# Four chained conditional layers (masked mixture, LoRA, routed MoE, gated expert) as one hand-synchronised four-queue kernel with split fp32r matmuls

A Trainium2 kernel in raw Bass, reviewed for correctness before it was run.

## The reference

~~~python
import numpy as np
import jax
import jax.numpy as jnp
def _softmax(x, axis=-1):
    return jax.nn.softmax(x, axis=axis)
def _gelu(x):
    return jax.nn.gelu(x, approximate=True)
def _silu(x):
    return jax.nn.silu(x)
def _sigmoid(x):
    return jax.nn.sigmoid(x)
def _layernorm(x, axis=-1, eps=1e-05):
    m = jnp.mean(x, axis=axis, keepdims=True)
    v = jnp.var(x, axis=axis, keepdims=True)
    return (x - m) / jnp.sqrt(v + eps)
def _scatter_add(tgt, idx, src, axis=0):
    return tgt.at[idx].add(src)
def _segment_sum(src, seg, n):
    return jax.ops.segment_sum(src, seg, n)
kernel_name = 'mk_cond_resid_d4_seqx_r8_8c8696'
def setup_inputs(seed: int=0):
    np.random.seed(seed)
    _w = jnp.asarray
    def _rec_inputs():
        import jax
        import jax.numpy as jnp
        _rk = jax.random.key(seed)
        x = 7.22e-05 + 1 * jax.random.normal(jax.random.fold_in(_rk, 1), (8, 256, 128), jnp.float32)
        _lenS = 256 - jax.random.randint(jax.random.fold_in(_rk, 7), (8,), 0, max(1, 256 // 4) + 1, jnp.int32)
        _lenS2 = 256 - jax.random.randint(jax.random.fold_in(_rk, 8), (8,), 0, max(1, 256 // 4) + 1, jnp.int32)
        cond_8 = jax.random.uniform(jax.random.fold_in(_rk, 11), (8, 8), jnp.float32, 0.0, 0.999837)
        return (x, cond_8)
    x, cond_8 = _rec_inputs()
    def _L0_cond_setup():
        import jax, jax.numpy as jnp
        import numpy as np
        key = jax.random.key(seed)
        k1, k2, k3, k4, k5 = jax.random.split(key, 5)
        B, N, T, O, G = (32, 32, 128, 128, 8)
        x = jax.random.normal(k1, (B, N, T), dtype=jnp.float32)
        y = jax.random.uniform(k2, (B, G), dtype=jnp.float32)
        weight = jax.random.normal(k3, (G, O, T), dtype=jnp.float32) * (1.0 / np.sqrt(T))
        mask = jax.random.uniform(k4, (O, T), dtype=jnp.float32)
        bias = jax.random.normal(k5, (O,), dtype=jnp.float32)
        return {'x': x, 'y': y, 'weight': weight, 'mask': mask, 'bias': bias}
    _L0_cond_all = _L0_cond_setup()
    _L0_cond_in = {k: v for k, v in _L0_cond_all.items() if k in ('weight', 'mask', 'bias')}
    del _L0_cond_all
    def _L1_cond_setup():
        import jax, jax.numpy as jnp
        import numpy as np
        R = 16
        ALPHA = 32.0
        SCALING = ALPHA / R
        key = jax.random.key(seed)
        ks = jax.random.split(key, 6)
        B, T, C, O, E = (16, 1500, 128, 128, 8)
        x = jax.random.normal(ks[0], (B, T, C), dtype=jnp.float32)
        w = jax.random.uniform(ks[1], (B, E), dtype=jnp.float32)
        W_base = jax.random.normal(ks[2], (O, C), dtype=jnp.float32) * 0.02
        b_base = jax.random.normal(ks[3], (O,), dtype=jnp.float32) * 0.02
        As = jax.random.normal(ks[4], (E, R, C), dtype=jnp.float32) * 0.02
        Bs = jax.random.normal(ks[5], (E, O, R), dtype=jnp.float32) * 0.02
        return {'x': x, 'w': w, 'W_base': W_base, 'b_base': b_base, 'As': As, 'Bs': Bs}
    _L1_cond_all = _L1_cond_setup()
    _L1_cond_in = {k: v for k, v in _L1_cond_all.items() if k in ('W_base', 'b_base', 'As', 'Bs')}
    del _L1_cond_all
    def _L2_cond_setup():
        import jax, jax.numpy as jnp
        import numpy as np
        TOP_K = 2
        NUM_MOE_LAYERS = 12
        def _gemma_mlp(x, gate_w, up_w, down_w):
            g = jnp.einsum('bsh,hi->bsi', x, gate_w)
            u = jnp.einsum('bsh,hi->bsi', x, up_w)
            return jnp.einsum('bsi,ih->bsh', jax.nn.gelu(g, approximate=True) * u, down_w)
        key = jax.random.key(seed)
        ks = jax.random.split(key, 8)
        B, S, H, I, E = (32, 32, 128, 512, 8)
        std = 0.02
        return {'x': jax.random.normal(ks[0], (B, S, H), jnp.float32), 'router_logits': jax.random.normal(ks[1], (B, E), jnp.float32), 'skill_gate': jax.random.normal(ks[2], (E, H, I), jnp.float32) * std, 'skill_up': jax.random.normal(ks[3], (E, H, I), jnp.float32) * std, 'skill_down': jax.random.normal(ks[4], (E, I, H), jnp.float32) * std, 'shared_gate': jax.random.normal(ks[5], (H, I), jnp.float32) * std, 'shared_up': jax.random.normal(ks[6], (H, I), jnp.float32) * std, 'shared_down': jax.random.normal(ks[7], (I, H), jnp.float32) * std}
    _L2_cond_all = _L2_cond_setup()
    _L2_cond_in = {k: v for k, v in _L2_cond_all.items() if k in ('skill_gate', 'skill_up', 'skill_down', 'shared_gate', 'shared_up', 'shared_down')}
    del _L2_cond_all
    def _L3_cond_setup():
        import jax, jax.numpy as jnp
        import numpy as np
        B, S, D = (16, 256, 128)
        E, H = (8, 256)
        key = jax.random.key(seed)
        ks = jax.random.split(key, 8)
        scale = 0.02
        x = jax.random.normal(ks[0], (B, S, D), dtype=jnp.float32)
        opcode_onehot = jax.random.uniform(ks[1], (B, E), dtype=jnp.float32)
        W_up = jax.random.normal(ks[2], (E, H, D), dtype=jnp.float32) * scale
        b_up = jnp.zeros((E, H), dtype=jnp.float32)
        W_gate = jax.random.normal(ks[3], (E, H, D), dtype=jnp.float32) * scale
        b_gate = jnp.zeros((E, H), dtype=jnp.float32)
        W_down = jax.random.normal(ks[4], (E, D, H), dtype=jnp.float32) * scale
        b_down = jnp.zeros((E, D), dtype=jnp.float32)
        return {'x': x, 'opcode_onehot': opcode_onehot, 'W_up': W_up, 'b_up': b_up, 'W_gate': W_gate, 'b_gate': b_gate, 'W_down': W_down, 'b_down': b_down}
    _L3_cond_all = _L3_cond_setup()
    _L3_cond_in = {k: v for k, v in _L3_cond_all.items() if k in ('W_up', 'b_up', 'W_gate', 'b_gate', 'W_down', 'b_down')}
    del _L3_cond_all
    return {'x': x, 'cond_8': cond_8, 'L0_cond_weight': _L0_cond_in['weight'], 'L0_cond_mask': _L0_cond_in['mask'], 'L0_cond_bias': _L0_cond_in['bias'], 'L1_cond_W_base': _L1_cond_in['W_base'], 'L1_cond_b_base': _L1_cond_in['b_base'], 'L1_cond_As': _L1_cond_in['As'], 'L1_cond_Bs': _L1_cond_in['Bs'], 'L2_cond_skill_gate': _L2_cond_in['skill_gate'], 'L2_cond_skill_up': _L2_cond_in['skill_up'], 'L2_cond_skill_down': _L2_cond_in['skill_down'], 'L2_cond_shared_gate': _L2_cond_in['shared_gate'], 'L2_cond_shared_up': _L2_cond_in['shared_up'], 'L2_cond_shared_down': _L2_cond_in['shared_down'], 'L3_cond_W_up': _L3_cond_in['W_up'], 'L3_cond_b_up': _L3_cond_in['b_up'], 'L3_cond_W_gate': _L3_cond_in['W_gate'], 'L3_cond_b_gate': _L3_cond_in['b_gate'], 'L3_cond_W_down': _L3_cond_in['W_down'], 'L3_cond_b_down': _L3_cond_in['b_down']}
def reference(x, cond_8, L0_cond_weight, L0_cond_mask, L0_cond_bias, L1_cond_W_base, L1_cond_b_base, L1_cond_As, L1_cond_Bs, L2_cond_skill_gate, L2_cond_skill_up, L2_cond_skill_down, L2_cond_shared_gate, L2_cond_shared_up, L2_cond_shared_down, L3_cond_W_up, L3_cond_b_up, L3_cond_W_gate, L3_cond_b_gate, L3_cond_W_down, L3_cond_b_down):
    import jax
    import jax.numpy as jnp
    def _L0_cond_ref(x, y, weight, mask, bias):
        import jax, jax.numpy as jnp
        import numpy as np
        masked_w = weight * mask[None, :, :]
        w_bot = jnp.einsum('bg,got->bot', y, masked_w)
        return jnp.einsum('bnt,bot->bno', x, w_bot) + bias
    def _L1_cond_ref(x, w, W_base, b_base, As, Bs):
        import jax, jax.numpy as jnp
        import numpy as np
        R = 16
        ALPHA = 32.0
        SCALING = ALPHA / R
        out = jnp.einsum('btc,oc->bto', x, W_base) + b_base
        h = jnp.einsum('btc,erc->bter', x, As)
        lora = jnp.einsum('bter,eor,be->bto', h, Bs, w)
        return out + lora * SCALING
    def _L2_cond_ref(x, router_logits, skill_gate, skill_up, skill_down, shared_gate, shared_up, shared_down):
        import jax, jax.numpy as jnp
        import numpy as np
        TOP_K = 2
        NUM_MOE_LAYERS = 12
        def _gemma_mlp(x, gate_w, up_w, down_w):
            g = jnp.einsum('bsh,hi->bsi', x, gate_w)
            u = jnp.einsum('bsh,hi->bsi', x, up_w)
            return jnp.einsum('bsi,ih->bsh', jax.nn.gelu(g, approximate=True) * u, down_w)
        B = x.shape[0]
        E = skill_gate.shape[0]
        rw = jax.nn.softmax(router_logits.astype(jnp.float32), axis=-1)
        w, sel = jax.lax.top_k(rw, TOP_K)
        w = w / w.sum(axis=-1, keepdims=True)
        w = w.astype(x.dtype)
        scale = 1.0 / NUM_MOE_LAYERS
        w = scale * w + (1.0 - scale) * jax.lax.stop_gradient(w)
        dense_w = jnp.zeros((B, E), x.dtype).at[jnp.arange(B)[:, None], sel].add(w)
        def step(acc, params):
            g, u, d, we = params
            return (acc + we[:, None, None] * _gemma_mlp(x, g, u, d), None)
        out, _ = jax.lax.scan(step, jnp.zeros_like(x), (skill_gate, skill_up, skill_down, dense_w.T))
        out = out + _gemma_mlp(x, shared_gate, shared_up, shared_down)
        return out
    def _L3_cond_ref(x, opcode_onehot, W_up, b_up, W_gate, b_gate, W_down, b_down):
        import jax, jax.numpy as jnp
        import numpy as np
        B, S, D = (16, 256, 128)
        E, H = (8, 256)
        expert = jnp.argmax(opcode_onehot, axis=-1)
        wu, bu = (W_up[expert], b_up[expert])
        wg, bg = (W_gate[expert], b_gate[expert])
        wd, bd = (W_down[expert], b_down[expert])
        up = jnp.einsum('bsd,bhd->bsh', x, wu) + bu[:, None, :]
        gate = jnp.einsum('bsd,bhd->bsh', x, wg) + bg[:, None, :]
        hidden = jax.nn.silu(up) * gate
        out = jnp.einsum('bsh,bdh->bsd', hidden, wd) + bd[:, None, :]
        return out
    x = x + _L0_cond_ref(x, cond_8, L0_cond_weight, L0_cond_mask, L0_cond_bias)
    x = x + _L1_cond_ref(x, cond_8, L1_cond_W_base, L1_cond_b_base, L1_cond_As, L1_cond_Bs)
    x = x + _L2_cond_ref(x, cond_8, L2_cond_skill_gate, L2_cond_skill_up, L2_cond_skill_down, L2_cond_shared_gate, L2_cond_shared_up, L2_cond_shared_down)
    x = x + _L3_cond_ref(x, cond_8, L3_cond_W_up, L3_cond_b_up, L3_cond_W_gate, L3_cond_b_gate, L3_cond_W_down, L3_cond_b_down)
    return x
_drawn_inputs = setup_inputs
def setup_inputs(seed=0):
    import zlib
    import numpy as np
    out = dict(_drawn_inputs(seed))
    spreads = {'L3_cond_b_up': (0.0, 0.8), 'L3_cond_b_gate': (0.0, 0.8), 'L3_cond_b_down': (0.0, 0.322)}
    factors = {'L1_cond_b_base': 4.871,
     'L2_cond_skill_gate': 3.502,
     'L2_cond_skill_up': 3.439,
     'L2_cond_skill_down': 3.378,
     'L3_cond_W_up': 3.686,
     'L3_cond_W_gate': 3.691,
     'L3_cond_W_down': 3.583,
     'L2_cond_shared_gate': 2.737,
     'L2_cond_shared_down': 2.678}
    for name, (base, spread) in spreads.items():
        noise = np.random.default_rng([zlib.crc32(name.encode()), seed]).standard_normal(out[name].shape)
        drawn = base * np.exp(spread * noise) if base else spread * noise
        out[name] = jnp.asarray(drawn.astype(out[name].dtype))
    for name, factor in factors.items():
        out[name] = (out[name] * factor).astype(out[name].dtype)
    return out
~~~

## The kernel

A first version; none has passed the check yet.

The kernel folds the first two linear layers into one 128×128 matrix per batch. It then runs the shared MLP, the top-2 experts and the argmax-expert MLP as a pipeline of 56 units over TensorE, ScalarE and VectorE. All expert weights stay in SBUF, and a slab-offset table computed on chip selects which ones to round into four rotating slots. Each fp32r product is taken as hi·hi + lo·hi + hi·lo to keep near-fp32 accuracy. Every ordering is an explicit counting semaphore, indexed by unit number so that the same formulas serve static code and `Fori` loops.

~~~python
from contextlib import ExitStack
import numpy as np
import concourse.bass as bass
from concourse import mybir
F32 = mybir.dt.float32
F32R = mybir.dt.float32r
I32 = mybir.dt.int32
ALU = mybir.AluOpType
ACT = mybir.ActivationFunctionType
AX_X = mybir.AxisListType.X
P = 128
B, S, D = 8, 256, 128
E = 8
RANK = 16
LORA_SCALE = 32.0 / RANK
I_MOE = 512
H_L3 = 256
TOKENS = B * S
PAIR = 2 * S
PAIRS = B // 2
SLAB = 3 * 256
SLAB_GU = 512
HALVES = I_MOE // 256
SLABS_EXPERTS = E * HALVES
SLABS_L3 = E
SHARED_AT = (SLABS_EXPERTS + SLABS_L3) * SLAB
SLABS = SLABS_EXPERTS + SLABS_L3 + HALVES
MOE_LAYER_SCALE = 1.0 / 12
TBLK = D // RANK
UNITS_SHARED = PAIRS * 4
UNITS_ROUTED = B * 4
PREPS = UNITS_ROUTED + B
R0 = UNITS_SHARED
T0 = UNITS_SHARED + UNITS_ROUTED
W_SLOTS = 4
DMA = 16
C_BLOCK = 0
C_DELTA = C_BLOCK + E
C_RANK = C_DELTA + RANK
C_IDENT = C_RANK + E
C_COLS = C_IDENT + P
def build(nc, xT, cond, consts, w_l0, lin, vecs, slabs, outT):
    with ExitStack() as ctx:
        def sb(name, shape, dt=F32):
            return ctx.enter_context(nc.sbuf_tensor(name, shape, dt))
        def bank(name):
            return ctx.enter_context(nc.psum_tensor(name, [P, 512], F32))
        def sem(name):
            return ctx.enter_context(nc.semaphore(name))
        w_all = sb("w_all", [P, SLABS * SLAB])
        x_in = sb("x_in", [P, TOKENS])
        cond_sb = sb("cond_sb", [P, B, E])
        const_sb = sb("const_sb", [P, C_COLS])
        w_l0_sb = sb("w_l0_sb", [P, TBLK, P])
        lin_sb = sb("lin_sb", [P, 4, P])
        vec_sb = sb("vec_sb", [P, 2 + 5 * E])
        block_of = const_sb[:, C_BLOCK:C_BLOCK + E]
        delta = const_sb[:, C_DELTA:C_DELTA + RANK]
        rank_e = const_sb[:, C_RANK:C_RANK + E]
        ident = const_sb[:, C_IDENT:C_IDENT + P]
        mask, lora_a, lora_bT, w_baseT = (lin_sb[:, k, :] for k in range(4))
        bias_l0, bias_l1 = vec_sb[:, 0:1], vec_sb[:, 1:2]
        bias_l3 = vec_sb[:, 2:].rearrange("p (k e) -> p k e", e=E)
        cond_blk = sb("cond_blk", [P, B, E])
        cond_row = sb("cond_row", [P, B])
        y_diag = sb("y_diag", [P, B, RANK])
        lora_bw = sb("lora_bw", [P, B, P])
        base_i = sb("base_i", [P, P])
        w0_b = sb("w0_b", [P, B, P])
        r1_b = sb("r1_b", [P, B, P])
        m_b = sb("m_b", [P, B, P])
        c_b = sb("c_b", [P, B])
        x_res = sb("x_res", [P, TOKENS])
        x_hi = sb("x_hi", [P, TOKENS], F32R)
        x_lo = sb("x_lo", [P, TOKENS], F32R)
        top1 = sb("top1", [P, B])
        shifted = sb("shifted", [P, B, E])
        expd = sb("expd", [P, B, E])
        exp_sum = sb("exp_sum", [P, B])
        probs = sb("probs", [P, B, E])
        hit = sb("hit", [P, 2, B, E])
        key = sb("key", [P, B, E])
        first = sb("first", [P, 2, B])
        one_hot = sb("one_hot", [P, 2, B, E])
        rest = sb("rest", [P, B, E])
        top2 = sb("top2", [P, B])
        picked = sb("picked", [P, 2, B, E])
        w_pick = sb("w_pick", [P, 2, B])
        w_sum = sb("w_sum", [P, B])
        w_norm = sb("w_norm", [P, 2, B])
        w_part = sb("w_part", [P, 2, B])
        w_route = sb("w_route", [P, 2 * B])
        slab_at = sb("slab_at", [1, PREPS], I32)
        bias_prod = sb("bias_prod", [P, 5, B, E])
        bias_b = sb("bias_b", [P, 5, B])
        sh_hi = sb("sh_hi", [P, HALVES * SLAB], F32R)
        sh_lo = sb("sh_lo", [P, HALVES * SLAB], F32R)
        w_hi = sb("w_hi", [P, W_SLOTS, SLAB], F32R)
        w_lo = sb("w_lo", [P, W_SLOTS, SLAB], F32R)
        h_act = sb("h_act", [P, 2, 512])
        h_full = sb("h_full", [P, 2, 512])
        h_hi = sb("h_hi", [P, 2, 512], F32R)
        h_lo = sb("h_lo", [P, 2, 512], F32R)
        gate_ps = [bank("gate0"), bank("gate1")]
        up_ps = [bank("up0"), bank("up1")]
        acc_ps = [bank("acc0"), bank("acc1")]
        spare = [bank("spare0"), bank("spare1")]
        d_small, d_lin, d_x, d_shared, d_experts, d_l3 = (
            sem(n) for n in ("d_small", "d_lin", "d_x", "d_shared", "d_experts", "d_l3"))
        d_out = sem("d_out")
        dve_step = sem("dve_step")
        y_ready, bw_ready = sem("y_ready"), sem("bw_ready")
        w0_sum, lora_sum = sem("w0_sum"), sem("lora_sum")
        w0_ready, r1_ready = sem("w0_ready"), sem("r1_ready")
        m_sum, m_ready = sem("m_sum"), sem("m_ready")
        c_sum, c_ready = sem("c_sum"), sem("c_ready")
        x2_sum, x2_ready, x2_hi, x2_lo = sem("x2_sum"), sem("x2_ready"), sem("x2_hi"), sem("x2_lo")
        shift_ready, exp_ready, table_ready = sem("shift_ready"), sem("exp_ready"), sem("table_ready")
        sh_hi_ready, sh_lo_ready = sem("sh_hi_ready"), sem("sh_lo_ready")
        gate_ready, up_ready = sem("gate_ready"), sem("up_ready")
        act_done, prod_done = sem("act_done"), sem("prod_done")
        h_hi_done, h_lo_done = sem("h_hi_done"), sem("h_lo_done")
        down_done, acc_read = sem("down_done"), sem("acc_read")
        gu_hi_done, gu_lo_done = sem("gu_hi_done"), sem("gu_lo_done")
        wd_hi_done, wd_lo_done = sem("wd_hi_done"), sem("wd_lo_done")
        x3_hi, x3_lo = sem("x3_hi"), sem("x3_lo")
        block = ctx.enter_context(nc.Block())
        def rows(ap, b):
            return ap.unsqueeze(1).to_broadcast([P, b, ap.shape[-1]])
        @block.sync
        def _(sp):
            sp.dma_start(cond_sb[:, :, :], cond.unsqueeze(0).to_broadcast([P, B, E])).then_inc(d_small, DMA)
            sp.dma_start(const_sb[:, :], consts).then_inc(d_small, DMA)
            sp.dma_start(vec_sb[:, :], vecs).then_inc(d_small, DMA)
            sp.dma_start(w_l0_sb[:, :, :], w_l0).then_inc(d_lin, DMA)
            sp.dma_start(lin_sb[:, :, :], lin).then_inc(d_lin, DMA)
            sp.dma_start(x_in[:, :], xT).then_inc(d_x, DMA)
            sp.dma_start(w_all[:, SHARED_AT:], slabs[:, SHARED_AT:]).then_inc(d_shared, DMA)
            for e in range(E):
                at = slice(e * HALVES * SLAB, (e + 1) * HALVES * SLAB)
                sp.dma_start(w_all[:, at], slabs[:, at]).then_inc(d_experts, DMA)
            for e in range(0, E, 2):
                at = slice((SLABS_EXPERTS + e) * SLAB, (SLABS_EXPERTS + e + 2) * SLAB)
                sp.dma_start(w_all[:, at], slabs[:, at]).then_inc(d_l3, DMA)
            for b in range(B):
                sp.wait_ge(acc_read, PAIRS + B + b + 1)
                sp.dma_start(outT[:, b * S:(b + 1) * S], x_in[:, b * S:(b + 1) * S]).then_inc(d_out, DMA)
            sp.wait_ge(d_out, B * DMA)
        @block.tensor
        def _(pe):
            def mm(out, lhsT, rhs, start, stop):
                return nc.tensor.matmul(out, lhsT, rhs, start=start, stop=stop)
            def split_product(out, a_hi, a_lo, b_hi, b_lo, start=True, stop=True):
                mm(out, a_hi, b_hi, start, False)
                mm(out, a_lo, b_hi, False, False)
                return mm(out, a_hi, b_lo, False, stop)
            pe.wait_ge(y_ready, 1)
            pe.wait_ge(d_lin, 2 * DMA)
            for k in range(TBLK):
                at = (k % 4) * P
                last = mm(spare[k // 4][:, at:at + P], w_l0_sb[:, k, :],
                          y_diag[:].rearrange("p b t -> p (b t)"), True, True)
                if k % 4 == 3:
                    last.then_inc(w0_sum, 1)
            pe.wait_ge(bw_ready, 1)
            for k in range(2):
                mm(gate_ps[k][:], lora_a, lora_bw[:, 4 * k:4 * k + 4, :].rearrange("p b o -> p (b o)"),
                   True, True).then_inc(lora_sum, 1)
            for k in range(2):
                pe.wait_ge(w0_ready, 2)
                pe.wait_ge(r1_ready, k + 1)
                for b in range(4 * k, 4 * k + 4):
                    at = (b % 4) * P
                    last = mm(up_ps[k][:, at:at + P], w0_b[:, b, :], r1_b[:, b, :], True, True)
                last.then_inc(m_sum, 1)
            for b in range(B):
                last = mm(acc_ps[1][:, b:b + 1], r1_b[:, b, :], bias_l0, True, True)
            last.then_inc(c_sum, 1)
            x2_banks = [acc_ps[0], spare[0], spare[1], acc_ps[0]]
            pe.wait_ge(d_x, DMA)
            for p in range(PAIRS):
                pe.wait_ge(m_ready, p // 2 + 1)
                if p == 3:
                    pe.wait_ge(x2_ready, 1)
                for k in range(2):
                    b = 2 * p + k
                    last = mm(x2_banks[p][:, k * S:(k + 1) * S], m_b[:, b, :],
                              x_in[:, b * S:(b + 1) * S], True, True)
                last.then_inc(x2_sum, 1)
            def banks_free(u, first_use):
                if not first_use:
                    pe.wait_ge(act_done, u - 1)
                    pe.wait_ge(prod_done, u - 1)
            def shared_up(p, c, first_use=False):
                u = 4 * p + c
                banks_free(u, first_use)
                at = (c // 2) * SLAB + (c % 2) * P
                tok = bass.ds(p * PAIR, PAIR)
                for out, off, done in ((gate_ps[c % 2], 0, gate_ready), (up_ps[c % 2], 256, up_ready)):
                    w = slice(at + off, at + off + P)
                    split_product(out[:], sh_hi[:, w], sh_lo[:, w], x_hi[:, tok], x_lo[:, tok]).then_inc(done, 1)
            def hidden_split(u):
                pe.wait_ge(h_hi_done, u + 1)
                pe.wait_ge(h_lo_done, u + 1)
            def shared_down(p, c, first_use=False):
                u = 4 * p + c
                hidden_split(u)
                if c == 0 and not first_use:
                    pe.wait_ge(acc_read, p)
                at = (c // 2) * SLAB + SLAB_GU + (c % 2) * P
                w = slice(at, at + P)
                split_product(acc_ps[0][:], sh_hi[:, w], sh_lo[:, w], h_hi[:, c % 2, :], h_lo[:, c % 2, :],
                              c == 0, c == 3).then_inc(down_done, 1)
            def slab_up(u, q, slot, b):
                banks_free(u, False)
                pe.wait_ge(gu_hi_done, q + 1)
                pe.wait_ge(gu_lo_done, q + 1)
                tok = bass.ds(b * S, S)
                for out, off, done in ((gate_ps[slot % 2], 0, gate_ready), (up_ps[slot % 2], 256, up_ready)):
                    for c in range(2):
                        w = slice(off + c * P, off + (c + 1) * P)
                        last = split_product(out[:, c * S:(c + 1) * S], w_hi[:, slot, w], w_lo[:, slot, w],
                                             x_hi[:, tok], x_lo[:, tok])
                    last.then_inc(done, 1)
            def slab_down(u, q, slot, acc, start, stop):
                hidden_split(u)
                pe.wait_ge(wd_hi_done, q + 1)
                pe.wait_ge(wd_lo_done, q + 1)
                for c in range(2):
                    w = slice(SLAB_GU + c * P, SLAB_GU + (c + 1) * P)
                    h = slice(c * S, (c + 1) * S)
                    last = split_product(acc[:, 0:S], w_hi[:, slot, w], w_lo[:, slot, w],
                                         h_hi[:, slot % 2, h], h_lo[:, slot % 2, h],
                                         start and c == 0, stop and c == 1)
                last.then_inc(down_done, 1)
            def routed_down(b, j):
                if j == 0:
                    pe.wait_ge(acc_read, PAIRS + b)
                slab_down(R0 + 4 * b + j, 4 * b + j, j, acc_ps[0], j == 0, j == 3)
            pe.wait_ge(sh_hi_ready, HALVES)
            pe.wait_ge(sh_lo_ready, HALVES)
            pe.wait_ge(x2_hi, PAIRS)
            pe.wait_ge(x2_lo, PAIRS)
            for c in range(4):
                shared_up(0, c, first_use=c < 2)
                if c >= 2:
                    shared_down(0, c - 2, first_use=True)
            with pe.Fori(1, PAIRS) as p:
                for c in range(4):
                    shared_up(p, c)
                    shared_down(p if c >= 2 else p - 1, (c + 2) % 4)
            for j in range(4):
                slab_up(R0 + j, j, j, 0)
                if j < 2:
                    shared_down(PAIRS - 1, j + 2)
                else:
                    routed_down(0, j - 2)
            with pe.Fori(1, B) as b:
                for j in range(4):
                    slab_up(R0 + 4 * b + j, 4 * b + j, j, b)
                    routed_down(b if j >= 2 else b - 1, (j + 2) % 4)
            def l3_down(t):
                pe.wait_ge(acc_read, PAIRS + B + t - 1 if t else PAIRS + B)
                slab_down(T0 + t, UNITS_ROUTED + t, t % 4, acc_ps[t % 2], True, True)
            for t in range(B):
                pe.wait_ge(x3_hi, t + 1)
                pe.wait_ge(x3_lo, t + 1)
                slab_up(T0 + t, UNITS_ROUTED + t, t % 4, t)
                if t < 2:
                    routed_down(B - 1, t + 2)
                else:
                    l3_down(t - 2)
            l3_down(B - 2)
            l3_down(B - 1)
        @block.scalar
        def _(act):
            act.wait_ge(shift_ready, 1)
            nc.scalar.activation(expd[:], shifted[:], ACT.Exp).then_inc(exp_ready, 1)
            act.wait_ge(d_shared, DMA)
            for k in range(HALVES):
                at = slice(k * SLAB, (k + 1) * SLAB)
                nc.scalar.activation(sh_hi[:, at], w_all[:, SHARED_AT + k * SLAB:SHARED_AT + (k + 1) * SLAB],
                                     ACT.Copy).then_inc(sh_hi_ready, 1)
            for p in range(PAIRS):
                act.wait_ge(x2_ready, p + 1)
                at = slice(p * PAIR, (p + 1) * PAIR)
                nc.scalar.activation(x_hi[:, at], x_res[:, at], ACT.Copy).then_inc(x2_hi, 1)
            def gelu(u, k):
                act.wait_ge(gate_ready, u + 1)
                if not (isinstance(u, int) and u < 2):
                    act.wait_ge(prod_done, u - 1)
                nc.scalar.activation(h_act[:, k, :], gate_ps[k][:], ACT.Gelu_apprx_tanh).then_inc(act_done, 1)
            def round_h(u, k):
                act.wait_ge(prod_done, u + 1)
                if not (isinstance(u, int) and u < 2):
                    act.wait_ge(down_done, u - 1)
                nc.scalar.activation(h_hi[:, k, :], h_full[:, k, :], ACT.Copy).then_inc(h_hi_done, 1)
            def round_gate_up(q):
                slot = q % 4 if isinstance(q, int) else q[1]
                q = q if isinstance(q, int) else q[0]
                at = act.value_load(slab_at[0:1, bass.ds(q, 1)], min_val=0, max_val=SHARED_AT - SLAB)
                if not (isinstance(q, int) and q < 4):
                    act.wait_ge(up_ready, q + R0 - 3)
                nc.scalar.activation(w_hi[:, slot, 0:SLAB_GU], w_all[:, bass.ds(at, SLAB_GU)],
                                     ACT.Copy).then_inc(gu_hi_done, 1)
            def round_down(q):
                slot = q % 4 if isinstance(q, int) else q[1]
                q = q if isinstance(q, int) else q[0]
                at = act.value_load(slab_at[0:1, bass.ds(q, 1)], min_val=0, max_val=SHARED_AT - SLAB)
                if not (isinstance(q, int) and q < 4):
                    act.wait_ge(down_done, q + R0 - 3)
                nc.scalar.activation(w_hi[:, slot, SLAB_GU:], w_all[:, bass.ds(at + SLAB_GU, SLAB - SLAB_GU)],
                                     ACT.Copy).then_inc(wd_hi_done, 1)
            def round_x3(b):
                act.wait_ge(acc_read, PAIRS + b + 1)
                at = bass.ds(b * S, S)
                nc.scalar.activation(x_hi[:, at], x_res[:, at], ACT.Copy).then_inc(x3_hi, 1)
            gelu(0, 0)
            for c in range(1, 4):
                round_h(c - 1, (c - 1) % 2)
                gelu(c, c % 2)
            with act.Fori(1, PAIRS - 1) as p:
                for c in range(4):
                    round_h(4 * p + c - 1, (c - 1) % 2)
                    gelu(4 * p + c, c % 2)
            act.wait_ge(table_ready, 1)
            act.wait_ge(d_experts, E * DMA)
            for c in range(4):
                u = 4 * (PAIRS - 1) + c
                round_h(u - 1, (u - 1) % 2)
                gelu(u, u % 2)
                if c >= 1:
                    round_gate_up(c - 1)
                if c == 3:
                    round_down(0)
            def routed_batch(b, static):
                for j in range(4):
                    u = R0 + 4 * b + j
                    round_h(u - 1, (j - 1) % 2)
                    gelu(u, j % 2)
                    round_gate_up(4 * b + j + 3 if static else (4 * b + j + 3, (j + 3) % 4))
                    round_down(4 * b + j + 1 if static else (4 * b + j + 1, (j + 1) % 4))
                    if j == 2 and not static:
                        round_x3(b - 1)
            routed_batch(0, True)
            act.wait_ge(d_l3, E // 2 * DMA)
            with act.Fori(1, B) as b:
                routed_batch(b, False)
            for t in range(B):
                u = T0 + t
                round_h(u - 1, (u - 1) % 2)
                act.wait_ge(gate_ready, u + 1)
                act.wait_ge(prod_done, u - 1)
                for c in range(2):
                    last = nc.scalar.activation(h_act[:, t % 2, c * S:(c + 1) * S],
                                                gate_ps[t % 2][:, c * S:(c + 1) * S], ACT.Silu,
                                                bias=bias_b[:, c, t:t + 1])
                last.then_inc(act_done, 1)
                if UNITS_ROUTED + t + 3 < PREPS:
                    round_gate_up(UNITS_ROUTED + t + 3)
                if UNITS_ROUTED + t + 1 < PREPS:
                    round_down(UNITS_ROUTED + t + 1)
                if t == 2:
                    round_x3(B - 1)
            round_h(T0 + B - 1, (B - 1) % 2)
        @block.vector
        def _(dve):
            V = nc.vector
            steps = [0]
            def then(ins):
                steps[0] += 1
                ins.then_inc(dve_step, 1)
                dve.wait_ge(dve_step, steps[0])
            def over_e(ap):
                return ap.unsqueeze(2).to_broadcast([P, B, E])
            dve.wait_ge(d_small, 3 * DMA)
            then(V.tensor_tensor(cond_blk[:], cond_sb[:], rows(block_of, B), ALU.mult))
            then(V.tensor_reduce(cond_row[:], cond_blk[:], AX_X, ALU.add))
            V.tensor_tensor(y_diag[:], cond_row[:].unsqueeze(2).to_broadcast([P, B, RANK]),
                            rows(delta, B), ALU.mult).then_inc(y_ready, 1)
            then(V.tensor_reduce(top1[:], cond_sb[:], AX_X, ALU.max))
            V.tensor_tensor(shifted[:], cond_sb[:], over_e(top1[:]), ALU.subtract).then_inc(shift_ready, 1)
            dve.wait_ge(d_lin, 2 * DMA)
            V.scalar_tensor_tensor(lora_bw[:], rows(lora_bT, B), LORA_SCALE,
                                   cond_row[:].unsqueeze(2).to_broadcast([P, B, P]),
                                   ALU.mult, ALU.mult).then_inc(bw_ready, 1)
            then(V.tensor_tensor(base_i[:], ident, w_baseT, ALU.add))
            for k in range(2):
                dve.wait_ge(w0_sum, k + 1)
                kk = slice(4 * k, 4 * k + 4)
                V.tensor_tensor(
                    w0_b[:].rearrange("o b (k t) -> o k b t", t=RANK)[:, kk],
                    spare[k][:].rearrange("o (k b t) -> o k b t", k=4, t=RANK),
                    mask.rearrange("o (k t) -> o k t", t=RANK)[:, kk].unsqueeze(2).to_broadcast([P, 4, B, RANK]),
                    ALU.mult).then_inc(w0_ready, 1)
            for k in range(2):
                dve.wait_ge(lora_sum, k + 1)
                V.tensor_tensor(r1_b[:, 4 * k:4 * k + 4, :], gate_ps[k][:].rearrange("c (b o) -> c b o", b=4),
                                rows(base_i[:], 4), ALU.add).then_inc(r1_ready, 1)
            for k in range(2):
                dve.wait_ge(m_sum, k + 1)
                dve.wait_ge(r1_ready, k + 1)
                V.tensor_tensor(m_b[:, 4 * k:4 * k + 4, :], up_ps[k][:].rearrange("c (b o) -> c b o", b=4),
                                r1_b[:, 4 * k:4 * k + 4, :], ALU.add).then_inc(m_ready, 1)
            dve.wait_ge(c_sum, 1)
            then(V.tensor_scalar(c_b[:], acc_ps[1][:, 0:B], bias_l1, None, ALU.add))
            x2_banks = [acc_ps[0], spare[0], spare[1], acc_ps[0]]
            def lo_x2(p):
                dve.wait_ge(x2_hi, p + 1)
                at = slice(p * PAIR, (p + 1) * PAIR)
                V.tensor_tensor(x_lo[:, at], x_res[:, at], x_hi[:, at].bitcast(F32),
                                ALU.subtract).then_inc(x2_lo, 1)
            for p in range(PAIRS):
                dve.wait_ge(x2_sum, p + 1)
                V.tensor_tensor(x_res[:, p * PAIR:(p + 1) * PAIR].rearrange("o (b s) -> o b s", b=2),
                                x2_banks[p][:].rearrange("o (b s) -> o b s", b=2),
                                c_b[:, 2 * p:2 * p + 2].unsqueeze(2).to_broadcast([P, 2, S]),
                                ALU.add).then_inc(x2_ready, 1)
                if p:
                    lo_x2(p - 1)
            lo_x2(PAIRS - 1)
            for k in range(HALVES):
                at = slice(k * SLAB, (k + 1) * SLAB)
                dve.wait_ge(sh_hi_ready, k + 1)
                dve.wait_ge(d_shared, DMA)
                V.tensor_tensor(sh_lo[:, at], w_all[:, SHARED_AT + k * SLAB:SHARED_AT + (k + 1) * SLAB],
                                sh_hi[:, at].bitcast(F32), ALU.subtract).then_inc(sh_lo_ready, 1)
            def routing():
                then(V.tensor_tensor(hit[:, 0], cond_sb[:], over_e(top1[:]), ALU.is_equal))
                then(V.tensor_tensor(key[:], hit[:, 0], rows(rank_e, B), ALU.mult))
                then(V.tensor_reduce(first[:, 0], key[:], AX_X, ALU.max))
                then(V.tensor_tensor(one_hot[:, 0], rows(rank_e, B), over_e(first[:, 0]), ALU.is_equal))
                then(V.scalar_tensor_tensor(rest[:], one_hot[:, 0], -3.0e38, cond_sb[:], ALU.mult, ALU.add))
                then(V.tensor_reduce(top2[:], rest[:], AX_X, ALU.max))
                then(V.tensor_tensor(hit[:, 1], rest[:], over_e(top2[:]), ALU.is_equal))
                then(V.tensor_tensor(key[:], hit[:, 1], rows(rank_e, B), ALU.mult))
                then(V.tensor_reduce(first[:, 1], key[:], AX_X, ALU.max))
                then(V.tensor_tensor(one_hot[:, 1], rows(rank_e, B), over_e(first[:, 1]), ALU.is_equal))
                dve.wait_ge(exp_ready, 1)
                then(V.tensor_reduce(exp_sum[:], expd[:], AX_X, ALU.add))
                then(V.reciprocal(exp_sum[:], exp_sum[:]))
                then(V.tensor_tensor(probs[:], expd[:], over_e(exp_sum[:]), ALU.mult))
                for k in range(2):
                    then(V.tensor_tensor(picked[:, k], probs[:], one_hot[:, k], ALU.mult))
                then(V.tensor_reduce(w_pick[:], picked[:], AX_X, ALU.add))
                then(V.tensor_tensor(w_sum[:], w_pick[:, 0], w_pick[:, 1], ALU.add))
                then(V.reciprocal(w_sum[:], w_sum[:]))
                then(V.tensor_tensor(w_norm[:], w_pick[:], rows(w_sum[:], 2), ALU.mult))
                then(V.tensor_scalar(w_part[:], w_norm[:], 1.0 - MOE_LAYER_SCALE, None, ALU.mult))
                then(V.scalar_tensor_tensor(w_route[:].rearrange("p (b k) -> p k b", k=2), w_norm[:],
                                            MOE_LAYER_SCALE, w_part[:], ALU.mult, ALU.add))
                table = slab_at[0:1, 0:UNITS_ROUTED].rearrange("p (b k h) -> p k b h", k=2, h=HALVES)
                for k in range(2):
                    for h in range(HALVES):
                        V.tensor_scalar(table[:, k, :, h], first[0:1, k], -float(HALVES * SLAB),
                                        float((E * HALVES + h) * SLAB), ALU.mult, ALU.add)
                V.tensor_scalar(slab_at[0:1, UNITS_ROUTED:], first[0:1, 0], -float(SLAB),
                                float((SLABS_EXPERTS + E) * SLAB), ALU.mult, ALU.add).then_inc(table_ready, 1)
                for k in range(5):
                    last = V.tensor_tensor(bias_prod[:, k], rows(bias_l3[:, k], B), one_hot[:, 0], ALU.mult)
                then(last)
                then(V.tensor_reduce(bias_b[:], bias_prod[:], AX_X, ALU.add))
            def lo_h(u, k):
                dve.wait_ge(h_hi_done, u + 1)
                if not (isinstance(u, int) and u < 2):
                    dve.wait_ge(down_done, u - 1)
                V.tensor_tensor(h_lo[:, k, :], h_full[:, k, :], h_hi[:, k, :].bitcast(F32),
                                ALU.subtract).then_inc(h_lo_done, 1)
            def product(u, k, weight=None):
                dve.wait_ge(act_done, u + 1)
                dve.wait_ge(up_ready, u + 1)
                if weight is None:
                    ins = V.tensor_tensor(h_full[:, k, :], h_act[:, k, :], up_ps[k][:], ALU.mult)
                else:
                    ins = V.scalar_tensor_tensor(h_full[:, k, :], h_act[:, k, :], weight, up_ps[k][:],
                                                 ALU.mult, ALU.mult)
                ins.then_inc(prod_done, 1)
            def add_acc(at, n, down):
                dve.wait_ge(down_done, down)
                V.tensor_tensor(x_res[:, bass.ds(at, n)], acc_ps[0][:, 0:n], x_res[:, bass.ds(at, n)],
                                ALU.add).then_inc(acc_read, 1)
            def lo_gate_up(q, slot):
                at = dve.value_load(slab_at[0:1, bass.ds(q, 1)], min_val=0, max_val=SHARED_AT - SLAB)
                dve.wait_ge(gu_hi_done, q + 1)
                V.tensor_tensor(w_lo[:, slot, 0:SLAB_GU], w_all[:, bass.ds(at, SLAB_GU)],
                                w_hi[:, slot, 0:SLAB_GU].bitcast(F32), ALU.subtract).then_inc(gu_lo_done, 1)
            def lo_down(q, slot):
                at = dve.value_load(slab_at[0:1, bass.ds(q, 1)], min_val=0, max_val=SHARED_AT - SLAB)
                dve.wait_ge(wd_hi_done, q + 1)
                V.tensor_tensor(w_lo[:, slot, SLAB_GU:], w_all[:, bass.ds(at + SLAB_GU, SLAB - SLAB_GU)],
                                w_hi[:, slot, SLAB_GU:].bitcast(F32), ALU.subtract).then_inc(wd_lo_done, 1)
            def lo_x3(b):
                dve.wait_ge(x3_hi, b + 1)
                at = bass.ds(b * S, S)
                V.tensor_tensor(x_lo[:, at], x_res[:, at], x_hi[:, at].bitcast(F32),
                                ALU.subtract).then_inc(x3_lo, 1)
            product(0, 0)
            for c in range(1, 4):
                lo_h(c - 1, (c - 1) % 2)
                product(c, c % 2)
            routing()
            def shared_pair(p, last):
                for c in range(4):
                    u = 4 * p + c
                    lo_h(u - 1, (c - 1) % 2)
                    if c == 1:
                        add_acc((p - 1) * PAIR, PAIR, 4 * p)
                    product(u, c % 2)
                    if last and c >= 1:
                        lo_gate_up(c - 1, c - 1)
                    if last and c == 3:
                        lo_down(0, 0)
            with dve.Fori(1, PAIRS - 1) as p:
                shared_pair(p, False)
            dve.wait_ge(table_ready, 1)
            dve.wait_ge(d_experts, E * DMA)
            shared_pair(PAIRS - 1, True)
            def routed_batch(b, start):
                for j in range(4):
                    u = R0 + 4 * b + j
                    lo_h(u - 1, (j - 1) % 2)
                    if j == 1:
                        if start:
                            add_acc((PAIRS - 1) * PAIR, PAIR, R0)
                        else:
                            add_acc((b - 1) * S, S, R0 + 4 * b)
                    product(u, j % 2, w_route[:, bass.ds(2 * b + j // 2, 1)])
                    lo_gate_up(4 * b + j + 3, (j + 3) % 4)
                    lo_down(4 * b + j + 1, (j + 1) % 4)
                    if j == 3 and not start:
                        lo_x3(b - 1)
            routed_batch(0, True)
            dve.wait_ge(d_l3, E // 2 * DMA)
            with dve.Fori(1, B) as b:
                routed_batch(b, False)
            def finish(t):
                dve.wait_ge(down_done, T0 + t + 1)
                at = slice(t * S, (t + 1) * S)
                V.scalar_tensor_tensor(x_in[:, at], acc_ps[t % 2][:, 0:S], bias_b[:, 4, t:t + 1], x_res[:, at],
                                       ALU.add, ALU.add).then_inc(acc_read, 1)
            for t in range(B):
                u = T0 + t
                lo_h(u - 1, (u - 1) % 2)
                if t == 1:
                    add_acc((B - 1) * S, S, T0)
                if t >= 2:
                    finish(t - 2)
                dve.wait_ge(act_done, u + 1)
                dve.wait_ge(up_ready, u + 1)
                for c in range(2):
                    at = slice(c * S, (c + 1) * S)
                    last = V.scalar_tensor_tensor(h_full[:, t % 2, at], up_ps[t % 2][:, at],
                                                  bias_b[:, 2 + c, t:t + 1], h_act[:, t % 2, at],
                                                  ALU.add, ALU.mult)
                last.then_inc(prod_done, 1)
                if UNITS_ROUTED + t + 3 < PREPS:
                    lo_gate_up(UNITS_ROUTED + t + 3, (t + 3) % 4)
                if UNITS_ROUTED + t + 1 < PREPS:
                    lo_down(UNITS_ROUTED + t + 1, (t + 1) % 4)
                if t == 3:
                    lo_x3(B - 1)
            lo_h(T0 + B - 1, (B - 1) % 2)
            finish(B - 2)
            finish(B - 1)
def constants():
    p = np.arange(P)
    c = np.zeros((P, C_COLS), np.float32)
    c[:, C_BLOCK:C_BLOCK + E] = p[:, None] // RANK == np.arange(E)
    c[:, C_DELTA:C_DELTA + RANK] = p[:, None] % RANK == np.arange(RANK)
    c[:, C_RANK:C_RANK + E] = E - np.arange(E)
    c[:, C_IDENT:] = np.eye(P)
    return c
def kernel(x, cond_8, L0_cond_weight, L0_cond_mask, L0_cond_bias, L1_cond_W_base, L1_cond_b_base,
           L1_cond_As, L1_cond_Bs, L2_cond_skill_gate, L2_cond_skill_up, L2_cond_skill_down,
           L2_cond_shared_gate, L2_cond_shared_up, L2_cond_shared_down, L3_cond_W_up, L3_cond_b_up,
           L3_cond_W_gate, L3_cond_b_gate, L3_cond_W_down, L3_cond_b_down):
    import concourse.bacc as bacc
    from concourse.bass_utils import run_bass_kernel_spmd
    a = np.asarray
    cat = np.concatenate
    def moe_slabs(gate, up, down):
        n = gate.shape[0]
        cols = [w.reshape(n, D, HALVES, 256).transpose(1, 0, 2, 3) for w in (gate, up)]
        rows = down.reshape(n, HALVES, 2, P, D).transpose(3, 0, 1, 2, 4).reshape(P, n, HALVES, 2 * D)
        return cat([*cols, rows], axis=3).reshape(P, n * HALVES * SLAB)
    up3, gate3 = (a(w).transpose(2, 0, 1) for w in (L3_cond_W_up, L3_cond_W_gate))
    down3 = a(L3_cond_W_down).transpose(2, 0, 1).reshape(2, P, E, D).transpose(1, 2, 0, 3).reshape(P, E, 2 * D)
    slabs = cat([
        moe_slabs(a(L2_cond_skill_gate), a(L2_cond_skill_up), a(L2_cond_skill_down)),
        cat([up3, gate3, down3], axis=2).reshape(P, E * SLAB),
        moe_slabs(a(L2_cond_shared_gate)[None], a(L2_cond_shared_up)[None], a(L2_cond_shared_down)[None]),
    ], axis=1)
    w_l0 = a(L0_cond_weight).reshape(E, D, TBLK, RANK).transpose(0, 3, 2, 1).reshape(P, TBLK, D)
    lin = np.stack([a(L0_cond_mask), a(L1_cond_As).reshape(P, D),
                    a(L1_cond_Bs).transpose(0, 2, 1).reshape(P, D), a(L1_cond_W_base).T], axis=1)
    chunks = [a(v).reshape(E, 2, P).transpose(2, 1, 0).reshape(P, 2 * E) for v in (L3_cond_b_up, L3_cond_b_gate)]
    vecs = cat([a(L0_cond_bias)[:, None], a(L1_cond_b_base)[:, None], *chunks, a(L3_cond_b_down).T], axis=1)
    data = {
        "xT": a(x).transpose(2, 0, 1).reshape(P, TOKENS), "cond": a(cond_8), "consts": constants(),
        "w_l0": w_l0, "lin": lin, "vecs": vecs, "slabs": slabs,
    }
    data = {k: np.ascontiguousarray(v) for k, v in data.items()}
    nc = bacc.Bacc("TRN2", target_bir_lowering=False, num_devices=1)
    args = {k: nc.dram_tensor(k, v.shape, F32, kind="ExternalInput").ap() for k, v in data.items()}
    outT = nc.dram_tensor("outT", (P, TOKENS), F32, kind="ExternalOutput").ap()
    build(nc, outT=outT, **args)
    r = run_bass_kernel_spmd(nc, [data], core_ids=[0])
    got = r.results[0]["outT"]
    return np.ascontiguousarray(got.reshape(P, B, S).transpose(1, 2, 0))
~~~

## The check

The check is the build for the chip, then a run in the instruction-level simulator with its race detector on. The run must end, and the outputs must be finite and agree with the reference within bounds. The ways it can end:

A. it passes
B. a data race: two accesses to the same memory (SBUF, PSUM or DRAM) that nothing orders, a PSUM bank conflict among them
C. a semaphore race: a wait that different increments can meet, or an increment or clear that is not ordered with a wait and can change what the wait sees
D. deadlock or hang: instructions wait on each other for ever, whether the build finds the cycle, the simulator stops, or the run times out
E. NaN or inf turns up in an output or on the way
F. wrong values: finite, but they differ from the reference by more than the check allows
G. a read of memory that was never written or still holds another tile's data, or an access out of bounds
H. the build refuses the kernel: no space, an operand or instruction that the hardware rules do not allow, or a check of the builder such as low-precision accumulation
I. the chip stops the program with an error

## The review, before the run

**Space.** `w_all` takes 79,872 B per partition and the whole set about 195.7 kB, under the roughly 208 KiB usable. The eight `[P, 512]` fp32 tensors fill the eight PSUM banks exactly.

**DMA semaphores.** `d_small`, `d_lin`, `d_experts`, `d_l3` and `d_out` are shared by several DMAs, but each is waited on only at its full total (48, 32, 128, 64, 128). No partial count is used. Every compute semaphore has one incrementing engine.

**Prologue banks.**
- `spare[0]` is rewritten for x2 after `pe.wait_ge(w0_ready, 2)`.
- `acc_ps[0]` is reused at p == 3 after `x2_ready`.
- `gate_ps` and `up_ps` enter the main phase with `first_use`. The earlier `r1_ready` and `m_ready` waits cover them.

**Gate and up banks.** `banks_free` waits for `act_done` and `prod_done` ≥ u-1, so unit u-2 has left the bank. R0 = 16 and T0 = 48 preserve parity.

**Hidden buffers.**
- `round_h(u)` and `lo_h(u)` wait for `down_done` ≥ u-1, which frees the slot of u-2.
- `product(u)` overwrites `h_full` after `lo_h(u-2)` read it on the same engine. `round_h(u-1)` waits for `prod_done` ≥ u, an increment later in the DVE queue than that read, and precedes `gelu(u)`. The order closes if completion is in order.

**Weight slots.** Slot q%4 was last used by unit R0+q-4. `up_ready` ≥ q+R0-3 and `down_done` ≥ q+R0-3 are the right counts. The loop at b=7 reaches q=34 for gate/up and 32 for down. The last section continues with 35..39 and 33..39, so there is no gap. `d_l3` is awaited before either loop.

**Accumulators.** `acc_read` reaches 4 when `routed_batch(0)` adds the last pair, then 4+b in batch b. This matches `PAIRS + b` in `routed_down`. `l3_down(2)` needs 13, which is `finish(0)`. The stores wait for 13+b.

**Deadlock.** `add_acc` at j == 1 waits for `down_done` R0+4b. PE issues that down after the up of unit R0+4b+1. That up needs only `product(R0+4b-1)` and slab 4b+1, both earlier in the DVE queue. `round_x3(b-1)` at j == 2 follows an `add_acc` that precedes `product` j=1. In the last section `finish(t-2)` needs PE iteration t, which depends on work DVE issued by t-1. No cycle found.

**x3 overwrite.** `round_x3(b)` replaces `x_hi` only after `acc_read` shows that all downs of batch b are done, so PE no longer reads those columns.

**Accumulation bits.** In `slab_up` the second chunk starts with start=True in the same bank as the first. The Trainium skill's PSUM page says this clears bits and not data, and the first group is already complete. Groups left open across units have `acc_ps[0]` to themselves.

**Layout and values.**
- `m_b` = R1 + W0ᵀR1 and `c_b` = R1ᵀb0 + b1 match the two layers.
- The slab table gives (E − first)·1536 + h·768, and (16+e)·768 for the last layer. Both are exact in fp32.
- Ties choose the lowest index. The −3e38 mask stays finite.
- The up/gate swap for the last layer is consistent between the packing, the Silu bias and `bias_b` rows 2–3.

**Same-engine reads.** Routing steps are chained by `then`. The VectorE page warns that a dependent read without a semaphore is stale, and no such read was found. The four table writes and the first four `bias_prod` writes rely on the increment of the last instruction in their run, which needs in-order completion.

**Least trust.** `w_route[:, bass.ds(2 * b + j // 2, 1)]` is a pointer scalar at a register-held offset. Close behind it are the `value_load` calls with a register index and the waits on register expressions. If the builder refuses any of these forms, the kernel does not build. Nothing in the code shows that it would.

Chances: A 56%, B 11%, C 3%, D 5%, E 1%, F 7%, G 3%, H 13%, I 1%.

Forecast: A.

## The result

The version passed the check.

## Why

The pass covers the whole check: the build accepted the kernel, the run ended without a reported race, and the outputs were finite and within bounds. No run with a line removed is shown, so each slip below is reasoned from the code and not run.

**Gate and up banks.** Unit u writes the banks that unit u-2 used. TensorE waits `pe.wait_ge(act_done, u - 1)` and `pe.wait_ge(prod_done, u - 1)`, so `gelu(u-2)` and `product(u-2)` have read them. The downs already issued reach only unit u-3 and prove nothing about `product(u-2)`. With u-2 in the second wait, a start=True matmul could overwrite `up_ps` during that read.

**Split hidden tiles.** `round_h(u)` overwrites the `h_hi` half that the down of unit u-2 reads. TensorE issues the up of u before that down, so `up_ready` does not cover it. `act.wait_ge(down_done, u - 1)` does. One count lower would guarantee only unit u-3. `h_lo` inherits the order, because `lo_h(u)` waits for `h_hi_done` ≥ u+1.

**The shared accumulator.** `routed_down(b, 0)` starts a new group in `acc_ps[0]`. Its hidden tile is ready once `lo_h(R0+4b)` is done, and VectorE issues `add_acc` just after that. Only `pe.wait_ge(acc_read, PAIRS + b)` keeps the matmul behind the read. The count is right: 4 pair reads, then one per batch. A wait one lower would leave the read and the overwrite unordered.

**Placement of `add_acc`.** VectorE issues it at j == 1. TensorE issues `routed_down(b, 0)` in its j == 2 step, ahead of the up for j == 3. Had `add_acc` come after `product` at j == 3, VectorE would wait for that up, and TensorE would wait before it for `acc_read`: a deadlock.

**Weight slots.** At unit u, ScalarE refills the gate/up part for u+3 and the down part for u+1. The gate/up slot last served u-1; `gelu(u)`, or the Silu step in the last section, has just waited for `gate_ready` ≥ u+1, which follows the ups of u-1 on TensorE. The down slot last served u-3; `round_h(u-1)` already waits for `down_done` ≥ u-2. The explicit waits on `q + R0 - 3` state the same facts again, so these slots have two guards.

**Last-layer weights.** At b = 7 the batch loop asks for gate/up slabs 31 to 34 and down slabs 29 to 32. Both `d_l3` waits stand before that loop. Placed after it, slabs 32 to 34 would be read with no wait on their load.

**Slab table.** `first` runs from 1 to 8, since some expert always equals the maximum. The largest last-layer offset is (24 − 1)·768 = 17664, exactly `max_val=SHARED_AT - SLAB`. A `rank_e` that reached 0 would give 18432 and leave that range.

**Same-engine reads.** In the prologue and in `routing()`, most dependent VectorE steps go through `then`; the unit pipeline orders its own through semaphores that pass through ScalarE or TensorE. The `m_b` add waits on VectorE's own `r1_ready` before it reads `r1_b`.

**Numerics.** Routing compares `cond_sb` directly, so rounding in `Exp` cannot change the picks. Each product of the MLP units is hi·hi + lo·hi + hi·lo; the folding products and the x2 product are plain fp32 matmuls.

The evidence does not settle how close the outputs came to the bounds, whether two terms would have been enough, or which redundant waits could go.

## On a chip

The ScalarE page of the Trainium skill says activations come from piecewise cubic tables with per-function error budgets, so the accuracy of `Exp`, Gelu and Silu on a chip remains open. From the code alone, `table_ready` and the increment after `bias_prod` stand for earlier VectorE writes of the same run and so rest on in-order completion, and the fp32r rounding is taken as the simulator models it. No chip run is shown.

## The review in hindsight

The forecast was right. What decided it was counting each semaphore in unit numbers across the static and looped parts: `acc_read` to 4, then 4+b; slabs 34 and 32 at the loop's end, then 35 and 33; and the `add_acc` chain followed back to `product(R0+4b-1)`. The place it trusted least, the register-held operands and waits, was accepted by the build.

One gap is real. For `h_full` the review closes only VectorE's own read. ScalarE's `round_h(u-2)` reads the same half, and the review names no line for it. `lo_h(u-2)` closes it, since it waits for `h_hi_done` ≥ u-1 before `product(u)` is issued.

The accuracy of the three-term split was not examined, and the `bias_b` hand-over to ScalarE went unmentioned. That one holds because ScalarE waits on `prod_done` counts issued after `routing()`.

## What to carry to other kernels

In a hand-synchronised pipeline, number the units once and write each wait as "all units up to n are done"; then check that number against the last reader of the buffer, including readers on a second engine. Follow each engine's issue order to see which waits carry the order alone and which are already implied, because a count too low in the first kind can leave a race, and one too high can hang. For loops that look ahead, compute the indices of the last trip and check that the loads they need were awaited before the loop. For offsets computed on chip, evaluate the largest one against the declared maximum.
